# A change to a kernel

A Trainium2 kernel in raw Bass. Each change is traced through the code before it is run; then its result is given, and at the end why.

## The inputs

From the reference program:

~~~python
kernel_name = 'mk_xattn_ffn_d1_seqx_r2_861f9f'
~~~

The reference program's inputs, by name, type and shape:

~~~text
x: float32 [2, 2048, 512]
ctx_1024: float32 [2, 77, 512]
L0_xattn_Wq: float32 [512, 512]
L0_xattn_bq: float32 [512]
L0_xattn_Wk: float32 [512, 512]
L0_xattn_bk: float32 [512]
L0_xattn_Wv: float32 [512, 512]
L0_xattn_bv: float32 [512]
L0_xattn_Wo: float32 [512, 512]
L0_xattn_bo: float32 [512]
L0_ffn_w_gate: float32 [1408, 512]
L0_ffn_w_up: float32 [1408, 512]
L0_ffn_w_down: float32 [512, 1408]
~~~

## The kernel

This version passes the check below. Parts that the changes do not touch are left out, as marked.

~~~python
from contextlib import ExitStack
import concourse.bass as bass
from concourse import mybir
F32 = mybir.dt.float32
F32R = mybir.dt.float32r
BF16 = mybir.dt.bfloat16
I16 = mybir.dt.int16
ACT = mybir.ActivationFunctionType
ALU = mybir.AluOpType
AX = mybir.AxisListType
P = 128
B, SEQ, E = 2, 2048, 512
CTX = 77
HEADS, HD = 16, 32
FF = 1408
EC = E // P
FC = FF // P
T = B * SEQ // P
# ... lines 19 to 26 left out
HALF_ROWS = HALF_HEADS * CTX
PV_CHUNKS = -(-HALF_ROWS // P)
VW = HD + 1
def pv_chunk(k):
    lo, hi = k * P, min((k + 1) * P, HALF_ROWS)
    return hi - lo, lo // CTX, (hi - 1) // CTX
PLACED = sum(pv_chunk(k)[2] - pv_chunk(k)[1] + 1 for k in range(PV_CHUNKS))
PV_HEADS = max(pv_chunk(k)[2] - pv_chunk(k)[1] + 1 for k in range(PV_CHUNKS))
BLK = 16
QMAX = 6.0
TINY = 1e-12
TIES_DOWN = 1.0 - 2.0 ** -23
EXP_MASK = 0x7F80
HALF_BIT = 0x0040
ULP_SHIFT = 2.0 ** 22
ULP_FLOOR = 1.5 * ULP_SHIFT
RING = 5
# ... lines 44 to 49 stand in the diff
    return not isinstance(value, int) or value > 0
def bcast(ap, n):
    return ap.unsqueeze(2).to_broadcast([ap.shape[0], ap.shape[1], n])
def blocks(ap):
    return ap.rearrange("p (b k) -> p b k", k=BLK)
class Part:
    def __init__(self, lo=None, hi=None):
        self.cols = slice(lo, hi)
        self.blocks = slice(lo and lo // BLK, hi and hi // BLK)
ALL = Part()
class Quant:
    def __init__(self, ctx, nc, name, n):
        nb = n // BLK
        sb = lambda s, shape, dt=F32: ctx.enter_context(nc.sbuf_tensor(f"{name}_{s}", shape, dt))
        sem = lambda s: ctx.enter_context(nc.semaphore(f"{name}_{s}"))
        self.amax, self.scale = sb("amax", [P, nb]), sb("scale", [P, nb])
        self.inv, self.ninv = sb("inv", [P, nb]), sb("ninv", [P, nb])
        self.z, self.magic = sb("z", [P, n]), sb("magic", [P, n], BF16)
        self.amax_ready, self.scale_ready = sem("amax_ready"), sem("scale_ready")
        self.inv_ready, self.ninv_ready = sem("inv_ready"), sem("ninv_ready")
        self.z_ready, self.shifted_ready = sem("z_ready"), sem("shifted_ready")
        self.magic_ready, self.sum_ready, self.grid_ready = sem("magic_ready"), sem("sum_ready"), sem("grid_ready")
    def block_max(self, v, src, part=ALL):
        v.tensor_reduce(self.amax[:, part.blocks], blocks(src[:, part.cols]), AX.X, ALU.max,
                        apply_absolute_value=True).then_inc(self.amax_ready, 1)
    def block_scale(self, v, done, factor=1.0 / QMAX, part=ALL):
        v.wait_ge(self.amax_ready, done)
        v.tensor_scalar(self.scale[:, part.blocks], self.amax[:, part.blocks], factor, TINY,
                        ALU.mult, ALU.max).then_inc(self.scale_ready, 1)
    def invert(self, v, done, part=ALL):
        v.wait_ge(self.scale_ready, done)
        v.reciprocal(self.inv[:, part.blocks], self.scale[:, part.blocks]).then_inc(self.inv_ready, 1)
    def negate(self, v, done, factor=1.0, part=ALL):
        v.wait_ge(self.inv_ready, done)
        v.tensor_scalar(self.ninv[:, part.blocks], self.inv[:, part.blocks], factor, -TIES_DOWN,
                        ALU.mult, ALU.mult).then_inc(self.ninv_ready, 1)
    def divide(self, v, done, src, part=ALL):
        v.wait_ge(self.ninv_ready, done)
        v.tensor_tensor(blocks(self.z[:, part.cols]), blocks(src[:, part.cols]), bcast(self.ninv[:, part.blocks], BLK),
                        ALU.mult).then_inc(self.z_ready, 1)
    def shift(self, s, done, part=ALL):
        s.wait_ge(self.z_ready, done)
        s.activation(self.magic[:, part.cols], self.z[:, part.cols], ACT.Copy, scale=ULP_SHIFT).then_inc(self.shifted_ready, 1)
    def make_magic(self, v, done, part=ALL):
        v.wait_ge(self.shifted_ready, done)
        magic = self.magic[:, part.cols].bitcast(I16)
        v.tensor_scalar(magic, magic, EXP_MASK, HALF_BIT, ALU.bitwise_and, ALU.bitwise_or).then_inc(self.magic_ready, 1)
    def add_magic(self, v, done, part=ALL):
        v.wait_ge(self.magic_ready, done)
        v.scalar_tensor_tensor(out=self.z[:, part.cols], in0=self.magic[:, part.cols], scalar=ULP_FLOOR,
                               in1=self.z[:, part.cols], op0=ALU.max, op1=ALU.add).then_inc(self.sum_ready, 1)
    def take_magic(self, v, done, part=ALL):
        v.wait_ge(self.sum_ready, done)
        v.scalar_tensor_tensor(out=self.z[:, part.cols], in0=self.magic[:, part.cols], scalar=ULP_FLOOR,
                               in1=self.z[:, part.cols], op0=ALU.max, op1=ALU.subtract).then_inc(self.grid_ready, 1)
    def rescale(self, v, done, out, part=ALL):
        v.wait_ge(self.grid_ready, done)
        return v.tensor_tensor(blocks(out[:, part.cols]), blocks(self.z[:, part.cols]),
                               bcast(self.scale[:, part.blocks], BLK), ALU.mult)
# ... lines 109 to 116 left out
class Shared:
    def __init__(self, ctx, nc):
        sb = lambda name, shape, dt=F32: ctx.enter_context(nc.sbuf_tensor(name, shape, dt))
        self.ident = sb("ident", [P, P])
        self.half_neg, self.eps = sb("half_neg", [P, 1]), sb("eps", [P, 1])
        self.minus_one, self.over_qmax = sb("minus_one", [P, 1]), sb("over_qmax", [P, 1])
        self.wguh, self.wgul = sb("wguh", [P, EC, 2 * FF], F32R), sb("wgul", [P, EC, 2 * FF], F32R)
        self.xin = sb("xin", [P, RING, E])
# ... lines 125 to 129 left out
        self.x1_stored, self.wd_stored = ctx.enter_context(nc.semaphore("x1_stored")), ctx.enter_context(nc.semaphore("wd_stored"))
GU_PIECES = 2 * FC
PIECES = GU_PIECES + FC
class FfnInput:
    def __init__(self, ctx, nc, k):
        sb = lambda name, shape: ctx.enter_context(nc.sbuf_tensor(name, shape, F32))
        sem = lambda name: ctx.enter_context(nc.semaphore(name))
# ... lines 137 to 140 left out
        self.x1_loaded = sem("f_x1_loaded")
        self.stats_ready, self.mv_ready, self.nmean_ready = sem("f_stats_ready"), sem("f_mv_ready"), sem("nmean_ready")
        self.veps_ready, self.rstd_ready, self.rstd_q_ready = sem("f_veps_ready"), sem("f_rstd_ready"), sem("rstd_q_ready")
        self.xc_ready, self.xq_ready = sem("xc_ready"), sem("xq_ready")
        self.xqT_done, self.xqh_ready, self.xql_ready = sem("xqT_done"), sem("xqh_ready"), sem("xql_ready")
    def x1(self, t):
        return self.k.xin[:, (t + T) % RING, :]
    def load(self, sp, t, src):
        if reached(t):
            sp.wait_ge(self.x1_loaded, 16 * t)
        sp.dma_start(self.x1(t), src).then_inc(self.x1_loaded, 16)
# ... lines 152 to 157 left out
    def scalars(self, pool, t):
        pool.wait_ge(self.mv_ready, t + 1)
        pool.tensor_tensor(self.nmean[:], self.mv[:, 0:1], self.k.minus_one[:], ALU.mult).then_inc(self.nmean_ready, 1)
        pool.tensor_tensor(self.veps[:], self.mv[:, 1:2], self.k.eps[:], ALU.add).then_inc(self.veps_ready, 1)
        pool.wait_ge(self.veps_ready, t + 1)
        if reached(t):
            pool.wait_ge(self.quant.ninv_ready, PIECES + t)
        pool.tensor_tensor(self.rstd[:], self.veps[:], self.k.half_neg[:], ALU.pow).then_inc(self.rstd_ready, 1)
        pool.wait_ge(self.rstd_ready, t + 1)
        pool.tensor_tensor(self.rstd_q[:], self.rstd[:], self.k.over_qmax[:], ALU.mult).then_inc(self.rstd_q_ready, 1)
    def centre(self, act, t):
# ... lines 169 to 172 left out
        act.activation(self.k.xn[:], self.x1(t), ACT.Identity, bias=self.nmean[:, 0:1], scale=1.0).then_inc(self.xc_ready, 1)
    def block_max(self, dve, t):
        dve.wait_ge(self.xc_ready, t + 1)
        self.quant.block_max(dve, self.k.xn[:])
    def invert(self, dve, t):
        dve.wait_ge(self.rstd_q_ready, t + 1)
        self.quant.block_scale(dve, PIECES + t + 1, factor=self.rstd_q[:, 0:1])
        self.quant.invert(dve, PIECES + t + 1)
    def divide(self, dve, t):
        self.quant.negate(dve, PIECES + t + 1, factor=self.rstd[:, 0:1])
        self.quant.divide(dve, PIECES + t + 1, self.k.xn[:])
    def rescale(self, dve, t):
        if reached(t):
            dve.wait_ge(self.xqT_done, t)
        self.quant.rescale(dve, PIECES + t + 1, self.k.w_q[:]).then_inc(self.xq_ready, 1)
    def transpose(self, pe, t):
        pe.wait_ge(self.xq_ready, t + 1)
        if reached(t):
            pe.wait_ge(self.xql_ready, t)
        for c in range(EC):
            last = pe.transpose(self.k.xn_ps[:, c * P:(c + 1) * P], self.k.w_q[:, c * P:(c + 1) * P], self.k.ident[:])
        last.then_inc(self.xqT_done, 1)
    def high(self, act, t):
        act.wait_ge(self.xqT_done, t + 1)
        act.activation(self.k.xnh[:].rearrange("p c k -> p (c k)"), self.k.xn_ps[:], ACT.Copy).then_inc(self.xqh_ready, 1)
    def low(self, dve, t):
        dve.wait_ge(self.xqh_ready, t + 1)
        dve.tensor_tensor(self.k.xnl[:].rearrange("p c k -> p (c k)"), self.k.xn_ps[:],
                          self.k.xnh[:].rearrange("p c k -> p (c k)").bitcast(F32), ALU.subtract).then_inc(self.xql_ready, 1)
def attention(nc, k, f, x, ctx_in, Wq, bq, Wk, bk, Wv, bv, Wo, bo, w_gate, w_up, w_down, x1_dram, wd_dram):
    with ExitStack() as ctx:
        sb = lambda name, shape, dt=F32: ctx.enter_context(nc.sbuf_tensor(name, shape, dt))
        ps = lambda name, shape: ctx.enter_context(nc.psum_tensor(name, shape, F32))
        sem = lambda name: ctx.enter_context(nc.semaphore(name))
        TP = 3
        ident = k.ident
# ... lines 209 to 219 left out
        x_loaded, piece_loaded, v_placed = sem("x_loaded"), sem("piece_loaded"), sem("v_placed")
# ... lines 221 to 252 left out
        w_loaded, in_loaded = [sem(f"w_loaded{i}") for i in range(4)], sem("in_loaded")
        ident_zero, ident_ready, const_ready = sem("ident_zero"), sem("ident_ready"), sem("const_ready")
        wt_done, wth_ready, wtl_ready = sem("wt_done"), sem("wth_ready"), sem("wtl_ready")
        small_done, small_ready = sem("small_done"), sem("small_ready")
        k_done, kbd_ready = sem("k_done"), sem("kbd_ready")
        v_done, v_ready = sem("v_done"), sem("v_ready")
        rows_loaded = sem("rows_loaded")
        zeroed, pool_consts = sem("zeroed"), sem("pool_consts")
        stats_ready, mv_ready, veps_ready, rstd_ready, xn_ready = (sem(n) for n in (
            "stats_ready", "mv_ready", "veps_ready", "rstd_ready", "xn_ready"))
        xb_ready = sem("xb_ready")
        xnT_done, xnh_ready, xnl_ready = sem("xnT_done"), sem("xnh_ready"), sem("xnl_ready")
        q_done, q_copied, qT_done, q_ready = sem("q_done"), sem("q_copied"), sem("qT_done"), sem("q_ready")
        s_done, smax_ready, nsmax_ready, probs_ready = (sem(n) for n in ("s_done", "smax_ready", "nsmax_ready", "probs_ready"))
        pT_done, pT_ready = sem("pT_done"), sem("pT_ready")
        pv_done, rsum_ready, att_ready = sem("pv_done"), sem("rsum_ready"), sem("att_ready")
        atT_done, ath_ready, atl_ready = sem("atT_done"), sem("ath_ready"), sem("atl_ready")
        wo_done, x1_ready, x1_stored = sem("wo_done"), sem("x1_ready"), k.x1_stored
        wq_ready, wT_done = sem("wq_ready"), sem("wT_done")
        wh_ready, wl_ready, wd_stored = sem("wh_ready"), sem("wl_ready"), k.wd_stored
        x_t = x.rearrange("b (t p) d -> (b t) p d", p=P)
        x1_t = x1_dram.rearrange("(t p) d -> t p d", p=P)
        LAST = T + 1
        LOOPS = [(4, TB), (TB + 1, GU_PIECES - 2), (GU_PIECES, T - 2)]
        def run(eng, iteration):
            a = 0
            for lo, hi in LOOPS + [(LAST + 1, LAST + 1)]:
                for one in range(a, lo):
                    iteration(one, one + 2)
                if lo < hi:
                    with eng.Fori(lo, hi) as i:
                        iteration(i, i + 2, down=(lo >= GU_PIECES))
                a = hi
# ... lines 286 to 291 left out
        def _(sp):
            def load(t):
                if reached(t):
                    sp.wait_ge(x_loaded, 16 * t)
                sp.dma_start(xin[:, t % RING, :], x_t[t]).then_inc(x_loaded, 16)
            def store(t):
                sp.wait_ge(x1_ready, t + 1)
                if reached(t):
                    sp.wait_ge(x1_stored, 16 * t)
                sp.dma_start(x1_t[t], x1[:, t % 2, :]).then_inc(x1_stored, 16)
            def load_piece(n):
                if n >= 2:
                    sp.wait_ge(wquant.z_ready, n - 1)
                if n >= 1:
                    sp.wait_ge(piece_loaded, 16 * n)
# ... lines 307 to 313 left out
                sp.dma_start(dst, src).then_inc(piece_loaded, 16)
            def store_piece(n):
                c = n - GU_PIECES
                sp.wait_ge(wl_ready, n + 1)
                sp.wait_ge(wh_ready, n + 1)
                if c >= 1:
                    sp.wait_ge(wd_stored, 16 * c)
                sp.dma_start(wd_dram[:, :, c, :], wd_out[:, c % 2].bitcast(F32)).then_inc(wd_stored, 16)
# ... lines 322 to 395 left out
        def _(pe):
# ... lines 397 to 512 left out
            def iteration(a, n, down=None):
                if valid(a):
                    project_q(a)
                if valid(a - 2):
                    transpose_att(a - 2)
                if valid(a - 1):
                    transpose_probs(a - 1)
                if valid(a):
                    transpose_q(a)
                if valid(a + 1):
                    transpose_xn(a + 1)
                if valid(a - 2):
                    project_out(a - 2)
                if valid(a):
                    scores(a)
                if valid(a - 1):
                    probs_v(a - 1)
                if piece(n):
                    transpose_piece(n)
                if first_input(a, 0):
                    pe.wait_ge(wl_ready, PIECES)
                    f.transpose(pe, 0)
# ... lines 535 to 548 left out
        def _(act):
            def att_high(t):
# ... lines 551 to 553 left out
                act.activation(ath[:].rearrange("p c k -> p (c k)"), w_ps[:], ACT.Copy).then_inc(ath_ready, 1)
            def q_copy(t):
# ... lines 556 to 558 left out
                act.activation(q[:], q_ps[:], ACT.Copy).then_inc(q_copied, 1)
            def piece_high(n, down):
# ... lines 561 to 570 left out
                act.activation(dst, xn_ps[:].rearrange("p (c k) -> p c k", k=P), ACT.Copy).then_inc(wh_ready, 1)
            def probs_copy(t):
                if reached(t):
                    act.wait_ge(pv_done, 2 * t)
                for bank in range(S_BANKS):
                    n0, n1 = 4 * bank, min(4 * bank + 4, 2 * PV_CHUNKS)
                    act.wait_ge(pT_done, S_BANKS * t + bank + 1)
                    act.activation(probsT[:, n0:n1, :].rearrange("p c k -> p (c k)"), s_ps[:, bank, 0:(n1 - n0) * P],
                                   ACT.Copy).then_inc(pT_ready, 1)
            def xn_high(t):
# ... lines 581 to 583 left out
                act.activation(xnh[:].rearrange("p c k -> p (c k)"), xn_ps[:], ACT.Copy).then_inc(xnh_ready, 1)
# ... lines 585 to 595 left out
            def iteration(a, n, down=None):
                down = n >= GU_PIECES if isinstance(n, int) else down
                if first_input(a, 0):
                    act.wait_ge(xnT_done, T)
                    f.centre(act, 0)
                if first_input(a, 1):
                    f.centre(act, 1)
                if valid(a):
                    q_copy(a)
                if valid(a - 2):
                    att_high(a - 2)
                if valid(a - 1):
                    probs_copy(a - 1)
                if piece(n):
                    wquant.shift(act, n + 1)
                if first_input(a):
                    wquant.shift(act, PIECES + a - T + 2)
                if valid(a + 1):
                    xn_high(a + 1)
                if valid(a):
                    exps(a)
                if piece(n):
                    piece_high(n, down)
                if first_input(a, 0):
                    act.wait_ge(q_done, T)
                    f.high(act, 0)
            def weight_high(i):
                for n in range(i * EC, (i + 1) * EC):
                    act.wait_ge(wt_done, n + 1)
                    act.activation((wkt, wvt, wqh, woh)[i][:, n % EC, :], tp[:, n % TP, :], ACT.Copy).then_inc(wth_ready, 1)
# ... lines 626 to 636 left out
        def _(dve):
            def att_low(t):
# ... lines 639 to 641 left out
                dve.tensor_tensor(atl[:].rearrange("p c k -> p (c k)"), w_ps[:],
                                  ath[:].rearrange("p c k -> p (c k)").bitcast(F32), ALU.subtract).then_inc(atl_ready, 1)
# ... lines 644 to 648 left out
            def xn_low(t):
                dve.wait_ge(xnh_ready, t + 1)
                dve.tensor_tensor(xnl[:].rearrange("p c k -> p (c k)"), xn_ps[:],
                                  xnh[:].rearrange("p c k -> p (c k)").bitcast(F32), ALU.subtract).then_inc(xnl_ready, 1)
            def residual(t):
                dve.wait_ge(wo_done, t + 1)
                dve.wait_ge(xb_ready, t + 1)
                if reached(t - 1):
                    dve.wait_ge(x1_stored, 16 * (t - 1))
                dve.tensor_tensor(x1[:, t % 2, :], w_ps[:], xin[:, t % RING, :], ALU.add).then_inc(x1_ready, 1)
            def score_max(t):
                if reached(t):
                    dve.wait_ge(probs_ready, S_BANKS * t)
                for bank in range(S_BANKS):
# ... lines 663 to 668 left out
                    dve.tensor_scalar(nsmax[:, h0:h1], smax[:, h0:h1], -SCALE, None, ALU.mult).then_inc(nsmax_ready, 1)
            def normalise_att(t):
                if reached(t):
                    dve.wait_ge(atT_done, t)
                for half in range(2):
# ... lines 674 to 678 left out
                    dve.tensor_tensor(att[:, half * 256:(half + 1) * 256].rearrange("p (h d) -> p h d", d=HD),
                                      o[:, :, 0:HD], bcast(rsum[:, heads], HD), ALU.mult).then_inc(att_ready, 1)
            def norm_stats(t):
                dve.wait_ge(x_loaded, 16 * (t + 1))
                dve.bn_stats(stats[:], xin[:, t % RING, :]).then_inc(stats_ready, 1)
# ... lines 684 to 686 left out
            def norm_apply(t):
# ... lines 688 to 690 left out
                dve.tensor_scalar(xn[:], xin[:, t % RING, :], mv[:, 0:1], rstd[:, 0:1],
                                  ALU.subtract, ALU.mult).then_inc(xn_ready, 1)
            def piece_quantised(n):
                if reached(n):
                    dve.wait_ge(wT_done, n)
                wquant.rescale(dve, n + 1, w_q[:]).then_inc(wq_ready, 1)
            def piece_low(n, down):
                dve.wait_ge(wh_ready, n + 1)
                if down:
                    c = n - GU_PIECES
                    high, low = (wd_out[:, c % 2, i, :].rearrange("p (c k) -> p c k", k=P) for i in range(2))
                else:
                    high, low = (w[:, :, bass.ds(n * P, P)] for w in (k.wguh, k.wgul))
                dve.tensor_tensor(low, xn_ps[:].rearrange("p (c k) -> p c k", k=P), high.bitcast(F32),
                                  ALU.subtract).then_inc(wl_ready, 1)
            def iteration(a, n, down=None):
                down = n >= GU_PIECES if isinstance(n, int) else down
# ... lines 708 to 712 left out
                if first_input(a):
                    f.block_max(dve, u)
                if valid(a - 2):
                    att_low(a - 2)
                if first_input(a):
                    f.invert(dve, u)
                    f.divide(dve, u)
                if piece(n):
                    wquant.block_scale(dve, n + 1)
                    wquant.invert(dve, n + 1)
                    wquant.negate(dve, n + 1)
                    wquant.divide(dve, n + 1, w)
                if valid(a):
                    q_bias(a)
                if piece(n):
                    wquant.make_magic(dve, n + 1)
                    wquant.add_magic(dve, n + 1)
                if first_input(a):
                    wquant.make_magic(dve, PIECES + u + 1)
                    wquant.add_magic(dve, PIECES + u + 1)
                if valid(a + 1):
                    xn_low(a + 1)
                if piece(n):
                    wquant.take_magic(dve, n + 1)
                if first_input(a):
                    wquant.take_magic(dve, PIECES + u + 1)
# ... lines 739 to 742 left out
                if first_input(a):
                    if u == 0:
                        dve.wait_ge(wT_done, PIECES)
                    f.rescale(dve, u)
# ... lines 747 to 750 left out
                elif a - T + 2 in (0, 1):
                    f.norm_stats(dve, a - T + 2)
# ... lines 753 to 756 left out
                if piece(n):
                    piece_low(n, down)
                if first_input(a, 0):
                    f.low(dve, 0)
            def biases():
                dve.wait_ge(ident_ready, 1)
                dve.tensor_copy(ident16[:], ident[:])
# ... lines 764 to 783 left out
                dve.wait_ge(v_done, b + 1)
                dve.tensor_tensor(vext[:, b, :, :, 0:HD].rearrange("s a h d -> s (a h) d"),
                                  vp[0:CTX, b, :].rearrange("s (h d) -> s h d", d=HD),
                                  bv_all[:].rearrange("s (h d) -> s h d", d=HD), ALU.add).then_inc(v_ready, 1)
            def weight_low(i):
                hi, lo = ((wqh, wql), (woh, wol))[i - 2]
                for n in range(i * EC, (i + 1) * EC):
                    dve.wait_ge(wth_ready, n + 1)
                    dve.tensor_tensor(lo[:, n % EC, :], tp[:, n % TP, :], hi[:, n % EC, :].bitcast(F32),
                                      ALU.subtract).then_inc(wtl_ready, 1)
            biases()
            iteration(-2, 0)
            iteration(-1, 1)
            values(0)
            values(1)
            weight_low(2)
# ... lines 800 to 806 stand in the diff
        ident = k.ident
# ... lines 808 to 817 stand in the diff
        hq_ps = ps("hq_ps", [P, 2, 4, P])
        d_ps = ps("d_ps", [P, E])
# ... lines 820 to 839 stand in the diff
            for a in range(LOOP_FROM):
                iteration(a)
            with eng.Fori(LOOP_FROM, LOOP_TO) as a:
                iteration(a)
            for a in range(LOOP_TO, LAST + 1):
                iteration(a)
        block = ctx.enter_context(nc.Block())
        @block.sync
        def _(sp):
            def store(t):
                sp.wait_ge(y_ready, t + 1)
# ... lines 851 to 869 stand in the diff
                if c == 0:
                    pe.wait_ge(f.xqh_ready, t + 1)
                    pe.wait_ge(f.xql_ready, t + 1)
                cols = slice(c * GU_N, (c + 1) * GU_N)
                if reached(GU * t + c - 1):
                    pe.wait_ge(silu_ready, GU * t + c - 1)
                split_matmuls(pe, g_ps[:, c % 2, 0:GU_N], [
                    (xqh[:, d, :], xql[:, d, :], k.wguh[:, d, cols], k.wgul[:, d, cols]) for d in range(EC)
                ]).then_inc(gate_done, 1)
            def up(t, c):
                cols = slice(FF + c * GU_N, FF + (c + 1) * GU_N)
                if reached(GU * t + c - 1):
                    pe.wait_ge(hid_ready, GU * t + c - 1)
# ... lines 883 to 931 stand in the diff
            def silu_of_gate(t, c):
                act.wait_ge(gate_done, GU * t + c + 1)
# ... lines 934 to 971 stand in the diff
            def gate_times_up(t, c):
                dve.wait_ge(silu_ready, GU * t + c + 1)
# ... lines 974 to 1071 stand in the diff
    import numpy as _np
    import concourse.bacc as _bacc
    from concourse.bass_utils import run_bass_kernel_spmd as _run
    nc = _bacc.Bacc("TRN2", target_bir_lowering=False, num_devices=1)
    arrays, args = {}, []
    for name in _INS:
        a = _np.ascontiguousarray(inputs[name])
        arrays[f"in_{name}_dram"] = a
        args.append(nc.dram_tensor(f"in_{name}_dram", a.shape, mybir.dt.from_np(a.dtype), kind="ExternalInput").ap())
    args.append(nc.dram_tensor("out_0_dram", (B, SEQ, E), F32, kind="ExternalOutput").ap())
    program(nc, *args)
    r = _run(nc, [arrays], core_ids=[0])
    return r.results[0]["out_0_dram"]
~~~

## The check

Each version is built for the chip and then run in the instruction-level simulator with its race detector on. The run must end, and the outputs must be finite and agree with the reference within bounds. A version can fail by a data race, a semaphore race, a deadlock, NaN or inf, wrong values, a read of memory that it has not written, or a refusal by the build. The simulator fills memory that was never written with NaN and refuses most reads of bytes that still belong to an earlier tile. The race detector takes semaphore waits and drains, with what follows from them, as order. Queue order serves between TensorE's matmuls and transposes, except in the row-tile case below; on another engine it does not order a compute instruction's write after an earlier compute instruction's read, whatever the distance. It also counts as data races, when nothing orders them, two engines on one PSUM bank and 32-partition quadrant, reads included; two matmuls from different row tiles of one tiling mode into one bank and quadrant; and two Pool instructions in which different Q7 cores both read or both write the same 16 partitions, the cores being counted from each operand's start partition. A wait on an engine's compute instruction covers its earlier compute instructions. Most reads of SBUF or PSUM bytes last written under another tensor's name are refused, padding included.

## Change 1, to the kernel above

~~~diff
--- before.py
+++ after.py
@@ -44,6 +44,7 @@
 GU_N = 352
 GU = FF // GU_N
 HQ_GROUPS = [(0, 4), (4, 8), (8, FC)]
+FB = FF // BLK
 def valid(t):
     return not isinstance(t, int) or 0 <= t < T
 def reached(value):
@@ -800,7 +801,7 @@
             weight_low(3)
             keys()
             run(dve, iteration)
-def feed_forward(nc, k, f, x1_dram, wd_dram, out):
+def feed_forward(nc, k, f, x1_dram, wd_dram, st_dram, out):
     with ExitStack() as ctx:
         sb = lambda name, shape, dt=F32: ctx.enter_context(nc.sbuf_tensor(name, shape, dt))
         sem = lambda name: ctx.enter_context(nc.semaphore(name))
@@ -808,10 +809,15 @@
         wd = sb("wd", [P, 2, FC, E], F32R)
         silu = sb("silu", [P, 2, GU_N])
         hid = sb("hid", [P, FF])
-        hidq = sb("hidq", [P, FF])
+        hqf = sb("hqf", [P, FC, P])
         hqh, hql = sb("hqh", [P, FC, P], F32R), sb("hql", [P, FC, P], F32R)
         y = sb("y", [P, 2, E])
         hquant = Quant(ctx, nc, "hquant", FF)
+        hg = sb("hg", [P, FF], BF16)
+        hgt = sb("hgt", [P, FC, P], BF16)
+        scale_cols = sb("scale_cols", [P, FB])
+        scale_rows = sb("scale_rows", [FB, P])
+        scale_wide = sb("scale_wide", [P, FC, P])
         ps = lambda name, shape: ctx.enter_context(nc.psum_tensor(name, shape, F32))
         g_ps = ps("g_ps", [P, 2, 512])
         u_ps = ps("u_ps", [P, 2, 512])
@@ -820,20 +826,22 @@
         wd_loaded = sem("wd_loaded")
         xqh, xql, xquant = k.xnh, k.xnl, k.quant
         gate_done, up_done, silu_ready, hid_ready = (sem(n) for n in ("gate_done", "up_done", "silu_ready", "hid_ready"))
-        hq_ready, hqT_done, hqh_ready, hql_ready = (sem(n) for n in ("hq_ready", "hqT_done", "hqh_ready", "hql_ready"))
+        cols_ready, rows_done, rows_ready = sem("cols_ready"), sem("rows_done"), sem("rows_ready")
+        rows_stored, wide_loaded, hgt_loaded = sem("rows_stored"), sem("wide_loaded"), sem("hgt_loaded")
+        hqf_ready, hqh_ready, hql_ready = sem("hqf_ready"), sem("hqh_ready"), sem("hql_ready")
+        last_ready, lastT_done, lasth_ready, lastl_ready = (sem(n) for n in (
+            "last_ready", "lastT_done", "lasth_ready", "lastl_ready"))
         down_done, y_ready, y_stored = sem("down_done"), sem("y_ready"), sem("y_stored")
         x1_t = x1_dram.rearrange("(t p) d -> t p d", p=P)
         out_t = out.rearrange("b (t p) d -> (b t) p d", p=P)
         NG = len(HQ_GROUPS)
+        END = T - 1
+        lasth, lastl = (w[:, 0, 0:FF].rearrange("p (c k) -> p c k", k=P) for w in (k.wguh, k.wgul))
         FIRST_PART, LAST_PART = Part(None, 2 * GU_N), Part(2 * GU_N, None)
-        def split(t):
-            return isinstance(t, int) and t in (0, T - 1)
-        def quantised(t, part=None):
-            if isinstance(t, int) and t == 0:
-                return 1 if part is FIRST_PART else 2
-            if isinstance(t, int) and t == T - 1:
-                return T + 1 if part is FIRST_PART else T + 2
-            return t + 2
+        def looped(t):
+            return not isinstance(t, int) or 0 <= t < END
+        def is_end(t):
+            return isinstance(t, int) and t == END
         LAST = T + 1
         LOOP_FROM, LOOP_TO = 4, T - 1
         def run(eng, iteration):
@@ -851,19 +859,39 @@
                 if reached(t):
                     sp.wait_ge(y_stored, 16 * t)
                 sp.dma_start(out_t[t], y[:, t % 2, :]).then_inc(y_stored, 16)
+            def scales_out(t):
+                sp.wait_ge(rows_ready, t + 1)
+                sp.dma_start(st_dram.rearrange("b (c k) -> (b c) k", k=P), scale_rows[:]).then_inc(rows_stored, 16)
+            def grid_transposed(t):
+                sp.wait_ge(hquant.grid_ready, t + 1)
+                if reached(t):
+                    sp.wait_ge(hqf_ready, t)
+                sp.dma_start_transpose(hgt[:], hg[:]).then_inc(hgt_loaded, 16)
+            def scales_in(t):
+                sp.wait_ge(rows_stored, 16 * (t + 1))
+                for b in range(P // BLK):
+                    sp.dma_start(scale_wide[b * BLK:(b + 1) * BLK, :, :].rearrange("p c k -> p (c k)"),
+                                 st_dram[b:b + 1, :].to_broadcast([BLK, FF])).then_inc(wide_loaded, 16)
             sp.wait_ge(k.wd_stored, 16 * FC)
             sp.dma_start(wd[:].bitcast(F32), wd_dram).then_inc(wd_loaded, 16)
             sp.wait_ge(k.x1_stored, 16 * T)
-            for t in range(T - RING):
-                store(t)
-                f.load(sp, t + RING, x1_t[t + RING])
-            for t in range(T - RING, T):
-                store(t)
+            for a in range(T + 3):
+                if looped(a - 1):
+                    scales_out(a - 1)
+                if valid(a - 3):
+                    store(a - 3)
+                    if a - 3 + RING < T:
+                        f.load(sp, a - 3 + RING, x1_t[a - 3 + RING])
+                if looped(a - 1):
+                    grid_transposed(a - 1)
+                    scales_in(a - 1)
             sp.wait_ge(y_stored, 16 * T)
         @block.gpsimd
         def _(pool):
-            with pool.Fori(2, T) as t:
-                f.scalars(pool, t)
+            def iteration(a):
+                if not isinstance(a, int) or 2 <= a + 1 < T:
+                    f.scalars(pool, a + 1)
+            run(pool, iteration)
         @block.tensor
         def _(pe):
             def gate(t, c):
@@ -883,49 +911,62 @@
                 split_matmuls(pe, u_ps[:, c % 2, 0:GU_N], [
                     (xqh[:, d, :], xql[:, d, :], k.wguh[:, d, cols], k.wgul[:, d, cols]) for d in range(EC)
                 ]).then_inc(up_done, 1)
-            def transpose_hq(t, g):
-                pe.wait_ge(hq_ready, quantised(t, FIRST_PART if g == 0 else LAST_PART))
-                if reached(NG * t + g - 1):
-                    pe.wait_ge(hql_ready, NG * t + g - 1)
+            def scales_transposed(t):
+                pe.wait_ge(cols_ready, t + 1)
+                if reached(t):
+                    pe.wait_ge(rows_ready, t)
+                pe.transpose(hq_ps[0:FB, 0, 0, :], scale_cols[:], ident[:]).then_inc(rows_done, 1)
+            def last_transposed(g):
+                pe.wait_ge(last_ready, 1 if g == 0 else 2)
+                if g < 2:
+                    pe.wait_ge(rows_ready, END)
+                else:
+                    pe.wait_ge(lastl_ready, g - 1)
                 c0, c1 = HQ_GROUPS[g]
                 for c in range(c0, c1):
-                    transposed = pe.transpose(hq_ps[:, g % 2, c - c0, :], hidq[:, c * P:(c + 1) * P], ident[:])
-                transposed.then_inc(hqT_done, 1)
+                    transposed = pe.transpose(hq_ps[:, g % 2, c - c0, :], hquant.z[:, c * P:(c + 1) * P], ident[:])
+                transposed.then_inc(lastT_done, 1)
             def down(t):
                 if reached(t):
                     pe.wait_ge(y_ready, t)
                 else:
                     pe.wait_ge(wd_loaded, 16)
+                high, low = (lasth, lastl) if is_end(t) else (hqh, hql)
                 for g, (c0, c1) in enumerate(HQ_GROUPS):
-                    pe.wait_ge(hqh_ready, NG * t + g + 1)
-                    pe.wait_ge(hql_ready, NG * t + g + 1)
+                    if is_end(t):
+                        pe.wait_ge(lasth_ready, g + 1)
+                        pe.wait_ge(lastl_ready, g + 1)
+                    elif g == 0:
+                        pe.wait_ge(hqh_ready, t + 1)
+                        pe.wait_ge(hql_ready, t + 1)
                     for c in range(c0, c1):
-                        pe.matmul(d_ps[:], hqh[:, c, :], wd[:, 0, c, :], start=(c == 0), stop=False)
-                        pe.matmul(d_ps[:], hqh[:, c, :], wd[:, 1, c, :], start=False, stop=False)
-                        summed = pe.matmul(d_ps[:], hql[:, c, :], wd[:, 0, c, :], start=False, stop=(c == FC - 1))
+                        pe.matmul(d_ps[:], high[:, c, :], wd[:, 0, c, :], start=(c == 0), stop=False)
+                        pe.matmul(d_ps[:], high[:, c, :], wd[:, 1, c, :], start=False, stop=False)
+                        summed = pe.matmul(d_ps[:], low[:, c, :], wd[:, 0, c, :], start=False, stop=(c == FC - 1))
                 summed.then_inc(down_done, 1)
             def iteration(a):
                 if valid(a):
                     gate(a, 0)
                     up(a, 0)
+                if looped(a - 1):
+                    scales_transposed(a - 1)
+                if valid(a):
                     gate(a, 1)
                     up(a, 1)
                     gate(a, 2)
-                if valid(a):
                     up(a, 2)
-                if valid(a - 1):
-                    transpose_hq(a - 1, 0)
-                if valid(a):
                     gate(a, 3)
-                if valid(a - 1):
-                    transpose_hq(a - 1, 1)
-                if valid(a):
-                    up(a, 3)
                 if valid(a + 1):
                     f.transpose(pe, a + 1)
-                if valid(a - 1):
-                    transpose_hq(a - 1, 2)
-                    down(a - 1)
+                if valid(a):
+                    up(a, 3)
+                if is_end(a - 1):
+                    last_transposed(0)
+                    last_transposed(1)
+                if valid(a - 2):
+                    down(a - 2)
+                if is_end(a - 1):
+                    last_transposed(2)
             run(pe, iteration)
         @block.scalar
         def _(act):
@@ -934,38 +975,55 @@
                 if reached(GU * t + c - 1):
                     act.wait_ge(hid_ready, GU * t + c - 1)
                 act.activation(silu[:, c % 2, :], g_ps[:, c % 2, 0:GU_N], ACT.Silu).then_inc(silu_ready, 1)
-            def hq_high(t, g):
-                act.wait_ge(hqT_done, NG * t + g + 1)
-                if g == 0:
-                    if reached(t):
-                        act.wait_ge(down_done, t)
-                    else:
-                        act.wait_ge(k.x1_stored, 16 * T)
+            def turn_scales(t):
+                act.wait_ge(hquant.scale_ready, t + 1)
+                if reached(t):
+                    act.wait_ge(rows_done, t)
+                act.activation(scale_cols[:].rearrange("p (b c) -> p b c", c=FC),
+                               hquant.scale[:].rearrange("p (c b) -> p b c", c=FC), ACT.Copy).then_inc(cols_ready, 1)
+            def scale_rows_out(t):
+                act.wait_ge(rows_done, t + 1)
+                if reached(t):
+                    act.wait_ge(rows_stored, 16 * t)
+                act.activation(scale_rows[:], hq_ps[0:FB, 0, 0, :], ACT.Copy).then_inc(rows_ready, 1)
+            def hq_high(t):
+                act.wait_ge(hqf_ready, t + 1)
+                if reached(t):
+                    act.wait_ge(down_done, t)
+                act.activation(hqh[:], hqf[:], ACT.Copy).then_inc(hqh_ready, 1)
+            def last_high(g):
+                act.wait_ge(lastT_done, g + 1)
                 c0, c1 = HQ_GROUPS[g]
-                act.activation(hqh[:, c0:c1, :], hq_ps[:, g % 2, 0:c1 - c0, :], ACT.Copy).then_inc(hqh_ready, 1)
+                act.activation(lasth[:, c0:c1, :], hq_ps[:, g % 2, 0:c1 - c0, :], ACT.Copy).then_inc(lasth_ready, 1)
             def iteration(a):
                 if valid(a + 1) and reached(a):
                     f.centre(act, a + 1)
-                if valid(a - 1):
-                    hquant.shift(act, quantised(a - 1), LAST_PART if split(a - 1) else ALL)
+                if looped(a - 1):
+                    turn_scales(a - 1)
+                    hquant.shift(act, a)
+                if is_end(a - 1):
+                    hquant.shift(act, T + 1, LAST_PART)
                 if valid(a + 1) and reached(a):
                     xquant.shift(act, PIECES + a + 2)
                 if valid(a):
-                    for c in range(3):
-                        silu_of_gate(a, c)
-                if valid(a - 1):
-                    hq_high(a - 1, 0)
-                if split(a):
-                    hquant.shift(act, quantised(a, FIRST_PART), FIRST_PART)
+                    silu_of_gate(a, 0)
+                if looped(a - 1):
+                    scale_rows_out(a - 1)
+                if valid(a):
+                    silu_of_gate(a, 1)
+                    silu_of_gate(a, 2)
+                if looped(a - 1):
+                    hq_high(a - 1)
+                if is_end(a):
+                    hquant.shift(act, T, FIRST_PART)
                 if valid(a):
                     silu_of_gate(a, 3)
-                if valid(a - 1):
-                    hq_high(a - 1, 1)
                 if valid(a + 1):
                     act.wait_ge(up_done, GU * (a + 1))
                     f.high(act, a + 1)
-                if valid(a - 1):
-                    hq_high(a - 1, 2)
+                if is_end(a - 1):
+                    for g in range(NG):
+                        last_high(g)
             run(act, iteration)
         @block.vector
         def _(dve):
@@ -974,98 +1032,107 @@
                 dve.wait_ge(up_done, GU * t + c + 1)
                 dve.tensor_tensor(hid[:, c * GU_N:(c + 1) * GU_N], u_ps[:, c % 2, 0:GU_N], silu[:, c % 2, :],
                                   ALU.mult).then_inc(hid_ready, 1)
-            def hq_low(t, g):
-                dve.wait_ge(hqh_ready, NG * t + g + 1)
+            def grid(t):
+                dve.wait_ge(hquant.sum_ready, t + 1)
+                if reached(t):
+                    dve.wait_ge(hgt_loaded, 16 * t)
+                dve.scalar_tensor_tensor(out=hg[:], in0=hquant.magic[:], scalar=ULP_FLOOR, in1=hquant.z[:],
+                                         op0=ALU.max, op1=ALU.subtract).then_inc(hquant.grid_ready, 1)
+            def hq_full(t):
+                dve.wait_ge(hgt_loaded, 16 * (t + 1))
+                dve.wait_ge(wide_loaded, 16 * (P // BLK) * (t + 1))
+                dve.tensor_tensor(hqf[:], hgt[:], scale_wide[:], ALU.mult).then_inc(hqf_ready, 1)
+            def hq_low(t):
+                dve.wait_ge(hqh_ready, t + 1)
+                dve.tensor_tensor(hql[:], hqf[:], hqh[:].bitcast(F32), ALU.subtract).then_inc(hql_ready, 1)
+            def last_low(g):
+                dve.wait_ge(lasth_ready, g + 1)
                 c0, c1 = HQ_GROUPS[g]
-                dve.tensor_tensor(hql[:, c0:c1, :], hq_ps[:, g % 2, 0:c1 - c0, :], hqh[:, c0:c1, :].bitcast(F32),
-                                  ALU.subtract).then_inc(hql_ready, 1)
+                dve.tensor_tensor(lastl[:, c0:c1, :], hq_ps[:, g % 2, 0:c1 - c0, :], lasth[:, c0:c1, :].bitcast(F32),
+                                  ALU.subtract).then_inc(lastl_ready, 1)
+            def quantise_last(part, done):
+                hquant.block_max(dve, hid[:], part)
+                hquant.block_scale(dve, done, part=part)
+                hquant.invert(dve, done, part=part)
+                hquant.negate(dve, done, part=part)
+                hquant.divide(dve, done, hid[:], part)
+            def round_last(part, done):
+                hquant.make_magic(dve, done, part)
+                hquant.add_magic(dve, done, part)
+                hquant.take_magic(dve, done, part)
+                hquant.rescale(dve, done, hquant.z[:], part).then_inc(last_ready, 1)
             def add_residual(t):
                 dve.wait_ge(down_done, t + 1)
                 if reached(t - 1):
                     dve.wait_ge(y_stored, 16 * (t - 1))
                 dve.tensor_tensor(y[:, t % 2, :], d_ps[:], f.x1(t), ALU.add).then_inc(y_ready, 1)
             def iteration(a):
-                h, x = valid(a - 1), valid(a + 1) and reached(a)
-                part, done = LAST_PART if split(a - 1) else ALL, quantised(a - 1)
+                h, x = looped(a - 1), valid(a + 1) and reached(a)
+                done = a
                 if h:
-                    hquant.block_max(dve, hid[:], part)
+                    hquant.block_max(dve, hid[:])
                 if x:
                     f.norm_stats(dve, a + 1)
                 if h:
-                    hquant.block_scale(dve, done, part=part)
-                    hquant.invert(dve, done, part=part)
-                    hquant.negate(dve, done, part=part)
-                    hquant.divide(dve, done, hid[:], part)
+                    if reached(a - 1):
+                        dve.wait_ge(cols_ready, a - 1)
+                    hquant.block_scale(dve, done)
+                    hquant.invert(dve, done)
+                    hquant.negate(dve, done)
+                    hquant.divide(dve, done, hid[:])
+                if is_end(a - 1):
+                    quantise_last(LAST_PART, T + 1)
+                if valid(a - 3):
+                    add_residual(a - 3)
                 if x:
                     f.block_max(dve, a + 1)
                     f.invert(dve, a + 1)
                     f.divide(dve, a + 1)
                 if h:
-                    hquant.make_magic(dve, done, part=part)
-                    hquant.add_magic(dve, done, part=part)
-                if valid(a - 2) and not (h and split(a - 1)):
-                    add_residual(a - 2)
+                    hquant.make_magic(dve, done)
+                    hquant.add_magic(dve, done)
                 if x:
                     xquant.make_magic(dve, PIECES + a + 2)
                 if h:
-                    hquant.take_magic(dve, done, part=part)
+                    grid(a - 1)
                 if x:
                     xquant.add_magic(dve, PIECES + a + 2)
                 if valid(a):
                     gate_times_up(a, 0)
-                if h:
-                    if reached(a - 1):
-                        dve.wait_ge(hqT_done, NG * (a - 1))
-                    hquant.rescale(dve, done, hidq[:], part).then_inc(hq_ready, 1)
-                if valid(a - 2) and h and split(a - 1):
-                    add_residual(a - 2)
                 if x:
                     xquant.take_magic(dve, PIECES + a + 2)
                     f.rescale(dve, a + 1)
                 if valid(a):
                     gate_times_up(a, 1)
-                if split(a):
-                    first = quantised(a, FIRST_PART)
+                    gate_times_up(a, 2)
+                if h:
+                    hq_full(a - 1)
+                    hq_low(a - 1)
+                if is_end(a):
                     dve.wait_ge(hid_ready, GU * a + 2)
-                    hquant.block_max(dve, hid[:], FIRST_PART)
-                    hquant.block_scale(dve, first, part=FIRST_PART)
-                    hquant.invert(dve, first, part=FIRST_PART)
-                    hquant.negate(dve, first, part=FIRST_PART)
-                    hquant.divide(dve, first, hid[:], FIRST_PART)
-                if valid(a):
-                    gate_times_up(a, 2)
-                if valid(a - 1):
-                    hq_low(a - 1, 0)
-                if split(a):
-                    hquant.make_magic(dve, first, FIRST_PART)
-                    hquant.add_magic(dve, first, FIRST_PART)
-                    hquant.take_magic(dve, first, FIRST_PART)
-                    if reached(a):
-                        dve.wait_ge(hqT_done, NG * a - 1)
-                    hquant.rescale(dve, first, hidq[:], FIRST_PART).then_inc(hq_ready, 1)
-                    if valid(a - 1):
-                        hq_low(a - 1, 1)
+                    dve.wait_ge(cols_ready, END)
+                    quantise_last(FIRST_PART, T)
+                    round_last(FIRST_PART, T)
+                if valid(a):
                     gate_times_up(a, 3)
-                else:
-                    if valid(a):
-                        gate_times_up(a, 3)
-                    if valid(a - 1):
-                        hq_low(a - 1, 1)
                 if valid(a + 1):
                     f.low(dve, a + 1)
-                if valid(a - 1):
-                    hq_low(a - 1, 2)
+                if is_end(a - 1):
+                    round_last(LAST_PART, T + 1)
+                    for g in range(NG):
+                        last_low(g)
                 if valid(a):
                     dve.wait_ge(hid_ready, GU * (a + 1))
             run(dve, iteration)
 def program(nc, x, ctx_in, Wq, bq, Wk, bk, Wv, bv, Wo, bo, w_gate, w_up, w_down, out):
     x1_dram = nc.dram_tensor("x1_dram", (B * SEQ, E), F32, kind="Internal").ap()
     wd_dram = nc.dram_tensor("wd_dram", (P, 2, FC, E), F32, kind="Internal").ap()
+    st_dram = nc.dram_tensor("st_dram", (P // BLK, FC * P), F32, kind="Internal").ap()
     with ExitStack() as ctx:
         k = Shared(ctx, nc)
         f = FfnInput(ctx, nc, k)
         attention(nc, k, f, x, ctx_in, Wq, bq, Wk, bk, Wv, bv, Wo, bo, w_gate, w_up, w_down, x1_dram, wd_dram)
-        feed_forward(nc, k, f, x1_dram, wd_dram, out)
+        feed_forward(nc, k, f, x1_dram, wd_dram, st_dram, out)
 _INS = ['x', 'ctx_1024', 'L0_xattn_Wq', 'L0_xattn_bq', 'L0_xattn_Wk', 'L0_xattn_bk', 'L0_xattn_Wv', 'L0_xattn_bv',
         'L0_xattn_Wo', 'L0_xattn_bo', 'L0_ffn_w_gate', 'L0_ffn_w_up', 'L0_ffn_w_down']
 def kernel(**inputs):
~~~

### Trace

1. Diff hunks, in order.
 - `FB = FF // BLK` = 88.
 - `feed_forward` gains `st_dram`.
 - `hidq` becomes `hqf`. New: `hg`, `hgt` (bf16), `scale_cols`, `scale_rows`, `scale_wide`.
 - Semaphores `hq_ready` and `hqT_done` go. `cols_ready`, `rows_done`, `rows_ready`, `rows_stored`, `wide_loaded`, `hgt_loaded`, `hqf_ready` and the `last*` set arrive.
 - `split`/`quantised` become `looped`/`is_end`, with END = 31. `lasth`/`lastl` alias row 0 of `wguh`/`wgul`. `LAST = T + 1` is a context line, unchanged.
 - SP: loop over `range(T + 3)` with `scales_out`, `store(a - 3)`, `grid_transposed`, `scales_in`.
 - Pool: `scalars(a + 1)` through `run`.
 - PE: `scales_transposed`, `last_transposed`, `down(a - 2)` in place of `down(a - 1)`.
 - ACT: `turn_scales`, `scale_rows_out`, `hq_high` on SBUF, `last_high`.
 - DVE: `grid`, `hq_full`, `hq_low`, `last_low`, `add_residual(a - 3)` in place of `a - 2`.
 - `program`: `st_dram` of (8, 1408).

2. Space. The feed-forward part was 45056 (`wd`) + 2816 + 5632 + 5632 + 11264 + 4096 + 9856 (`hquant`) = 84352 bytes. It gains 2816 + 2816 + 352 + 512 + 5632 = 12128, giving 96480. Shared: 90112 for the two weight tensors, 10240 `xin`, 512 `ident`, four [P, 512] fp32 buffers 8192, quant 3584, a few small columns: about 112.7 thousand. The total is near 209200 against about 208 KiB (the Trainium skill's SBUF page). Some shared declarations are left out, so the sum is an estimate; it appears to fit.

3. Layout of the scales. `scale_cols[t, b*11+c] = scale[t, c*8+b]`. The transpose gives row b*11+c in `hq_ps[0:88, 0, 0, :]`, and `"b (c k) -> (b c) k"` stores that row at `st_dram[b, c*128+t]`. `scale_wide[16b..16b+15, c, t]` then holds the scale of block c*8+b. `hgt[p, c, t]` is feature c*128+p, whose block is c*8 + p//16. The indices match. The grid values up to 6 fit bf16 exactly.

4. Is the DMA transpose legal? `sp.dma_start_transpose(hgt[:], hg[:])` goes from SP, 2-byte, 128 partitions, into SBUF, which the skill's DMA page asks for. All transposes are on one stream. Whether the builder takes the 3-D destination is not shown, so a small doubt stays.

5. Reuse of `hg`, `hgt`, `scale_wide`. For t = 5: `grid(5)` waits `hgt_loaded` 80, so the read of `hg` by transpose 4 is over. `grid_transposed(5)` waits `grid_ready` 6 and `hqf_ready` 5, so `hq_full(4)` has read `hgt` and `scale_wide`; `scales_in(5)` follows on SP. Its eight DMAs add 128, and `hq_full(5)` waits 16*8*6 = 768, the full sum. No later DMA can supply part of it. Closed.

6. Can `scales_out(6)` overwrite `st_dram` while `scales_in(5)` reads? It waits `rows_ready` 7, from `scale_rows_out(6)` in ACT iteration 7. ACT iteration 6 has `hq_high(5)`, which waits `hqf_ready` 6, met only after `wide_loaded` 768. Closed.

7. `hqf` written by `hq_full(t)` after `hq_low(t-1)` read it on the same DVE queue: queue order alone does not serve. `hq_full` waits `hgt_loaded`, whose DMA waited `grid_ready` t+1, an increment by a DVE instruction later than `hq_low(t-1)`. Closed. `hquant.scale` is held by `dve.wait_ge(cols_ready, a - 1)`.

8. Cycle in a middle trip, a = 10? `hq_high(9)` waits `down_done` 9, which is `down(8)` at the end of PE iteration 10. Before it PE needs `silu_ready` 42, `xq_ready` 12 and `hid_ready` 42. ACT has issued silu 0 to 2, and DVE has done `f.rescale` and `gate_times_up(10, 1)` before `hq_full(9)`. `down(8)` itself needs `y_ready` 8, from `add_residual(7)` early in DVE iteration 10, and `hqh_ready` 9 from iteration 9. No cycle.

9. The last tile's path. Loop tiles 0 to 30 leave the `hquant` counters at 31; FIRST_PART makes 32 = T and LAST_PART 33 = T+1, as the waits say. `last_transposed(0)` and `(1)` wait `rows_ready` 31, and `(2)` waits `lastl_ready` 1 before rewriting slot 0. `lasth` overwrites `wguh` only after `lastT_done`, and those transposes follow `up(31, 3)` on PE. Closed.

10. The removed `act.wait_ge(k.x1_stored, 16 * T)` guarded the first `hqh` write. `hq_high(0)` now waits `hqf_ready` 1, which rests on DMAs that SP issues after its own `x1_stored` wait. `scale_cols` and `hg` are written first without that chain; which attention buffers lie beneath them depends on lines left out, so no finding there.

11. The tail of `run`. It does `range(4)`, `Fori(4, 31)`, then `for a in range(LOOP_TO, LAST + 1)`. With T = 32 and LAST = 33 that is a = 31, 32, 33. PE: `down(a - 2)` gives `down(29)`, `down(30)`, `down(31)`; all tiles are covered. DVE: `if valid(a - 3): add_residual(a - 3)` gives tiles 28, 29, 30. Does tile 31 get its residual elsewhere? `add_residual` has just this one call in the new DVE iteration, and a = 34 is never reached. The old `a - 2` form reached 31 at a = 33; the shift by one has no extra trip.

12. Consequence. `y_ready` is incremented only in `add_residual`, once each for tiles 0 to 30, so it ends at 31. SP runs its own `for a in range(T + 3)`, hence up to a = 34. There `valid(31)` holds and `store(31)` executes `sp.wait_ge(y_ready, 32)`. No instruction is left that increments it. SP never reaches the store, and the final `sp.wait_ge(y_stored, 16 * T)` would stay at 496 against 512 as well. PE's `down(31)` waits `y_ready` 31, not 32, and completes; only SP remains stuck.

13. Pool: `scalars` runs for a+1 = 2 to 31, the same tiles as before. Closed.

14. Weighing. The missing thirty-fifth trip on DVE is certain on every schedule: a wait for 32 on a semaphore that stops at 31. The transpose's acceptance by the build and the unseen buffers under `scale_cols` or `hg` are only possible faults, though either would show earlier. The forecast is a hang at the last store.

Verdict before the run: it deadlocks (chance of passing: 2 in 100).

### Result

The version deadlocked.

~~~text
DeadlockException: Deadlock detected!
simulate(): machine quiescent with 5 timeline(s) still parked — deadlock:
  The program has branches, so an instruction said to be still to come may never run.
  Core 0: SP is stuck at I-4009 (EventSemaphore, just before kernel.py:861): y_ready (Sem205) is 31 and must be >= 32. Everything found on this core that adds to it has run; DVE I-5637 (TensorTensor, kernel.py:1068) is the last in program order.
  Core 0: PL is stuck at I-5652 (EventSemaphore): barrier_Pool_Activation_PE_DVE_SP_gather (Sem96) is 3 and must be >= 4. SP I-5649 (Drain, just after kernel.py:861) would add 1, but comes 3 instructions after I-4009, where SP is stuck.
  Core 0: DVE is stuck at I-5648 (EventSemaphore, just after kernel.py:1068): barrier_Pool_Activation_PE_DVE_SP_release (Sem97) is 0 and must be >= 1. PL I-5653 (EventSemaphore) would add 4, but comes 1 instruction after I-5652, where PL is stuck.
  Core 0: PE is stuck at I-5646 (EventSemaphore, just after kernel.py:945): barrier_Pool_Activation_PE_DVE_SP_release (Sem97) is 0 and must be >= 1. PL I-5653 (EventSemaphore) would add 4, but comes 1 instruction after I-5652, where PL is stuck.
  Core 0: ACT is stuck at I-5644 (EventSemaphore, just after kernel.py:997): barrier_Pool_Activation_PE_DVE_SP_release (Sem97) is 0 and must be >= 1. PL I-5653 (EventSemaphore) would add 4, but comes 1 instruction after I-5652, where PL is stuck.
~~~

## Trying a fix

Steps 11 and 12 found this fault. SP is stuck at I-4009, where `y_ready` (Sem205) is 31 and must be >= 32; DVE I-5637 was the last increment. The barrier waits follow from it. The shared trip range in `feed_forward` has to reach 34.

~~~diff
--- before.py
+++ after.py
@@ -843,5 +843,5 @@
         def is_end(t):
             return isinstance(t, int) and t == END
-        LAST = T + 1
+        LAST = T + 2
         LOOP_FROM, LOOP_TO = 4, T - 1
         def run(eng, iteration):
~~~

At a = 34 only DVE has work: `add_residual(31)` waits `down_done` 32 and `y_stored` 480, both supplied without it, and raises `y_ready` to 32. The guards keep PE, ACT and Pool empty on that trip, and no space is added. The last store then brings `y_stored` to 512. What remains open is a race report or wrong values that the hang hid, perhaps from buffers laid over those of the left-out attention lines; a pass is the likelier outcome. Chance of passing: 83 in 100.

The patched version passed the check.

The pass confirms that the trip a = 34 supplies the missing residual and that the hang hid no second fault that this check finds; the patched version was not run on a chip. The patch cures the fault and gives up no overlap or part of the change. The forecast's "At a = 34 only DVE has work" is true of `run` alone: SP's own loop executes `store(31)` on that trip. No other printed place needs mending.

## Why change 1 failed

The code decides the case: a wait for at least a value is met only when the increments that reach its semaphore add up to it. Before the change, `add_residual(a - 2)` reached the last tile on the last trip of `run`, and SP stored one tile for each residual. A chip would hang too, as the Trainium skill's page on debugging hangs lists an unsatisfiable semaphore wait as a cause (not run on a chip).

The trace in hindsight. Steps 11 and 12 decided it, and their counts hold. Step 12 is false in "only SP remains stuck": the message shows five timelines parked, four of them at the closing barrier as a consequence.

Step 2 rested on an estimate with some declarations left out, and step 4 on unseen builder behaviour. The program was built and the patched version passed, which settles both as far as the check goes. Step 10 left open what lies under `scale_cols` and `hg`. The patched version keeps those lines and the check reported nothing there, but what lies beneath them is not printed.

To carry over. When a change moves a pipeline stage one iteration later, recount the shared loop's last trip against the deepest stage, and compare it with any engine that carries its own range, as SP does here with `range(T + 3)`.
